# A change to a kernel

A Trainium2 kernel in raw Bass. Each change is traced through the code before it is run; then its result is given, and at the end why.

## The inputs

The reference program's inputs, by name, type and shape:

~~~text
x: float32 [4, 256, 256]
ctx_1024: float32 [4, 256, 128]
L0_attn_q_kernel: float32 [256, 2048]
L0_attn_k_kernel: float32 [256, 512]
L0_attn_v_kernel: float32 [256, 512]
L0_attn_out_kernel: float32 [2048, 256]
L0_xattn_Wq: float32 [128, 128]
L0_xattn_bq: float32 [128]
L0_xattn_Wk: float32 [128, 128]
L0_xattn_bk: float32 [128]
L0_ffn_shared_w1: float32 [2, 256, 176]
L0_ffn_shared_b1: float32 [2, 176]
L0_ffn_shared_w2: float32 [2, 176, 256]
L0_ffn_shared_b2: float32 [2, 256]
L0_ffn_routed_w1: float32 [16, 256, 176]
L0_ffn_routed_b1: float32 [16, 176]
L0_ffn_routed_w2: float32 [16, 176, 256]
L0_ffn_routed_b2: float32 [16, 256]
L0_ffn_centroids: float32 [16, 256]
L0_ffn_bias: float32 [16]
~~~

## The kernel

This version passes the check below. Parts that the changes do not touch are left out, as marked.

~~~python
from contextlib import ExitStack
import numpy as np
import concourse.bass as bass
from concourse import mybir
F32 = mybir.dt.float32
F32R = mybir.dt.float32r
ALU = mybir.AluOpType
ACT = mybir.ActivationFunctionType
AX = mybir.AxisListType
P = 128
B, T, C = 4, 256, 256
KC = C // P
TT = T // P
NT = B * TT
H, HK, D = 16, 4, 128
G = H // HK
W = 128
SCALE = float(1.0 / np.sqrt(D))
MASKED = -1e30
CX = 128
NS, NR, KR, FF = 2, 16, 4, 176
NE = NS + NR
F = NE * FF
NC = -(-F // P)
LAST = F - (NC - 1) * P
GB = 16
EPS = 1e-5
THETA = 10000.0
# ... lines 29 to 49 stand in the diff
    return NROPE * b + ROPES.index(s) + 1
def split_count(b, s):
    return NSPLIT * b + SPLITS.index(s) + 1
def head_count(b, h):
    return H * b + h + 1 + AHEAD
# ... lines 55 to 70 left out
def decoder_layer(nc, x, ctx_in, wq, wk, wv, wo, xwq, xbq, xwk, xbk, sw1, sb1, sw2, sb2,
                  rw1, rb1, rw2, rb2, cent, gbias, cos_c, sin_c, mask_c, ident_c, out, gates_d):
    es = ExitStack()
    with es:
        def sb(name, shape, dt=F32, where=es):
            return where.enter_context(nc.sbuf_tensor(name, shape, dt))
        def sem(name):
            return es.enter_context(nc.semaphore(name))
        bank = [es.enter_context(nc.psum_tensor(f"bank{i}", [P, HALF], F32)) for i in range(8)]
        proj_bank, score_bank, prob_bank = bank[0:2], bank[2:4], bank[4:6]
# ... lines 81 to 86 stand in the diff
        ln_std = sb("ln_std", [P, NT])
        ln_rstd = sb("ln_rstd", [P, NT])
        att = ExitStack()
        stage = sb("stage", [P, 4, 1024], F32, att)
        wq_hi = sb("wq_hi", [P, KC, H * D], F32R, att)
        wq_lo = sb("wq_lo", [P, KC, H * D], F32R, att)
        wk_hi = sb("wk_hi", [P, KC, HK * D], F32R, att)
        wk_lo = sb("wk_lo", [P, KC, HK * D], F32R, att)
        wv_hi = sb("wv_hi", [P, KC, HK * D], F32R, att)
        wv_lo = sb("wv_lo", [P, KC, HK * D], F32R, att)
        wo_hi = sb("wo_hi", [P, H, C], F32R, att)
        wo_lo = sb("wo_lo", [P, H, C], F32R, att)
# ... lines 99 to 112 left out
        top = sb("top", [P, 2, 2], F32, att)
        ntop = sb("ntop", [P, 2, 2], F32, att)
        probs = sb("probs", [P, RING, 3 * W], F32, att)
# ... lines 116 to 121 stand in the diff
        oT_lo = sb("oT_lo", [P, 2, HALF], F32R, att)
        att.close()
# ... lines 124 to 141 stand in the diff
        x2T = sb("x2T", [P, KC, N])
        x2T_hi = sb("x2T_hi", [P, KC, N], F32R)
        x2T_lo = sb("x2T_lo", [P, KC, N], F32R)
# ... lines 145 to 170 left out
        ld_ident, ld_tables, ld_res = sem("ld_ident"), sem("ld_tables"), sem("ld_res")
        ld_xb = sem("ld_xb")
        ld_stage = [sem(f"ld_stage{i}") for i in range(4)]
        w_hi, w_lo = sem("w_hi"), sem("w_lo")
        projected, emptied = sem("projected"), sem("emptied")
        swap_done, rope_mul, rope_add = sem("swap_done"), sem("rope_mul"), sem("rope_add")
        split_hi = sem("split_hi")
        scored, score_read, top_done = sem("scored"), sem("score_read"), sem("top_done")
        exp_done, rsum_done, norm_done = sem("exp_done"), sem("rsum_done"), sem("norm_done")
        turned, pT_hi_done, pT_done = sem("turned"), sem("pT_hi_done"), sem("pT_done")
        pv_done, oT_hi_done, oT_done = sem("pv_done"), sem("oT_hi_done"), sem("oT_done")
        attn_done, res_done = sem("attn_done"), sem("res_done")
        ld_ctx, ld_w1, ld_w2, ld_small = sem("ld_ctx"), sem("ld_w1"), sem("ld_w2"), sem("ld_small")
# ... lines 184 to 194 left out
        wq_v = wq.rearrange("(k p) n -> p k n", p=P)
        wk_v = wk.rearrange("(k p) n -> p k n", p=P)
        wv_v = wv.rearrange("(k p) n -> p k n", p=P)
        wo_v = wo.rearrange("(h p) n -> p h n", p=P)
        ctx_v = ctx_in.rearrange("b (t p) c -> p (b t) c", p=P)
# ... lines 200 to 210 stand in the diff
        @block.sync
        def _(sp):
            sp.dma_start(ident[:], ident_c).then_inc(ld_ident, 16)
            sp.dma_start(xb[:], x[0].rearrange("(t p) c -> p t c", p=P)).then_inc(ld_xb, 16)
            for n in range(4):
                sp.dma_start(stage_view(n), PIECES[n][0]).then_inc(ld_stage[n % 4], 16)
                if n == 0:
# ... lines 218 to 223 stand in the diff
            sp.dma_start(res[:], x_tiles).then_inc(ld_res, 16)
# ... lines 225 to 231 stand in the diff
            for k in range(KC):
                sp.dma_start(w1_v[:, k, 0:NS], s1[:, k]).then_inc(ld_w1, 16)
                sp.dma_start(w1_v[:, k, NS:NE], r1[:, k]).then_inc(ld_w1, 16)
# ... lines 235 to 241 left out
            sp.dma_start(w2_raw[0:part, full, :], s2[full * P:SF]).then_inc(ld_w2, 16)
            sp.dma_start(w2_raw[part:P, full, :], r2[0:first]).then_inc(ld_w2, 16)
            sp.dma_start(w2_raw[:, full + 1:NC - 1, :],
# ... lines 245 to 255 stand in the diff
            sp.dma_start(b2_rows[NR:NR + NS, :], sb2).then_inc(ld_small, 16)
            sp.wait_ge(dve, place("dve", "b1 cleared"))
            s_b, r_b = sb1.rearrange("e f -> (e f)"), rb1.rearrange("e f -> (e f)")
# ... lines 259 to 288 left out
            sp.wait_ge(stored, 16 * NT)
        @block.tensor
        def _(e):
# ... lines 292 to 295 left out
            def slot(b, s):
                n, kind, j = SLOTS.index(s), s[0], int(s[1])
                o = proj_bank[n % 2]
                if not (isinstance(b, int) and b == 0 and n < 2):
                    e.wait_ge(emptied, slot_count(b, s) - 2)
                if kind == "x":
                    e.wait_ge(ld_xb, 16 * (b + 1))
# ... lines 303 to 316 stand in the diff
                            f = slice((2 * j + a) * D, (2 * j + a + 1) * D)
                            mm = three(o[:, a * T:(a + 1) * T], wh[:, k, f], wl[:, k, f],
                                       xT_hi[:, k, :], xT_lo[:, k, :], k == 0, k == KC - 1)
                mm.then_inc(projected, 1)
            def score(b, h):
                s = h // 2
                e.wait_ge(rope_add, rope_count(b, f"q{s}"))
                e.wait_ge(score_read, head_count(b, h - 2))
                q = queryT[:, s % 4, h % 2, :]
                o = score_bank[h % 2]
                nc.tensor.matmul(o[:, 0:W], q[:, 0:W], keyT[:, h // G, 0:W], start=True, stop=True)
# ... lines 328 to 333 stand in the diff
                    mm = nc.tensor.transpose(prob_bank[h % 2][:, k * W:(k + 1) * W],
# ... lines 335 to 343 stand in the diff
                for kind in kinds:
                    t = 0 if kind < 2 else 1
                    mm = three(pv_bank[:], v_hi[:, t, f], v_lo[:, t, f],
                               pT_hi[:, g % 2, kind, :, :].rearrange("p a q -> p (a q)"),
                               pT_lo[:, g % 2, kind, :, :].rearrange("p a q -> p (a q)"),
                               kind == kinds[0], kind == kinds[-1])
                mm.then_inc(pv_done, 1)
# ... lines 351 to 357 stand in the diff
                    mm = three(attn_bank[:, blk * C:(blk + 1) * C], oT_hi[:, blk, q], oT_lo[:, blk, q],
                               wo_hi[:, G * g + a, :], wo_lo[:, G * g + a, :],
                               g == 0 and blk == 0 and a == 0, g == HK - 1 and a == G - 1,
# ... lines 361 to 389 stand in the diff
                n[0] += 1
# ... lines 391 to 427 stand in the diff
                    for t in range(TT):
                        mm = nc.tensor.transpose(bank[b][:, k * T + t * P:k * T + (t + 1) * P],
                                                 x1[:, TT * b + t, k * P:(k + 1) * P], ident[:])
                step(mm, f"x1T {b}")
            for b in range(B):
                after("act", f"x1T {b}"), after("act", f"attT {b}")
                for t in range(TT):
                    for k in range(KC):
                        mm = nc.tensor.matmul(bank[4 + b][:, t * T:(t + 1) * T], x1T[:, b, k, t * P:(t + 1) * P],
# ... lines 437 to 443 left out
            mm = nc.tensor.transpose(bank[0][:, 64:64 + NC], b1_rows[:], ident[0:NC, 0:NC])
# ... lines 445 to 515 left out
        def _(e):
            def piece(n):
                e.wait_ge(ld_stage[n % 4], 16 * (n // 4 + 1))
                nc.scalar.copy(PIECES[n][1], stage_view(n)).then_inc(w_hi, 1)
            def slot(b, s):
                n, kind, j = SLOTS.index(s), s[0], int(s[1])
                o = proj_bank[n % 2]
                e.wait_ge(projected, slot_count(b, s))
                if kind == "x":
                    nc.scalar.copy(xT_hi[:, j, :], o[:, 0:T]).then_inc(split_hi, 1)
                elif kind == "v":
                    nc.scalar.copy(v_hi[:, j, :], o[:]).then_inc(split_hi, 1)
                else:
                    r = ROPES.index(s)
                    if not (isinstance(b, int) and b == 0 and r < 2):
                        e.wait_ge(rope_mul, rope_count(b, s) - 2)
                    half = D // 2
                    nc.scalar.copy(swapped[0:half, r % 2, :], o[half:D, :])
                    nc.scalar.copy(swapped[half:D, r % 2, :], o[0:half, :]).then_inc(swap_done, 1)
            def softmax_exp(b, h):
                u, w = h % 2, h % RING
                e.wait_ge(top_done, head_count(b, h))
                e.wait_ge(norm_done, head_count(b, h - RING))
                nc.scalar.activation(probs[:, w, 0:W], scores[:, u, 0:W], ACT.Exp, bias=ntop[:, u, 0:1],
                                     scale=SCALE, accum_out=psums[:, w, 0:1])
                nc.scalar.activation(probs[:, w, W:3 * W], scores[:, u, W:3 * W], ACT.Exp, bias=ntop[:, u, 1:2],
                                     scale=SCALE, accum_out=psums[:, w, 1:2]).then_inc(exp_done, 1)
            def probs_hi(b, h):
                e.wait_ge(turned, head_count(b, h))
                nc.scalar.copy(pT_hi[:, (h // G) % 2, :, h % G, :],
                               prob_bank[h % 2][:, 0:3 * W].rearrange("p (k q) -> p k q", k=3)).then_inc(pT_hi_done, 1)
# ... lines 547 to 581 stand in the diff
                n[0] += 1
                ins.then_inc(act, 1)
            def after(name):
# ... lines 585 to 607 stand in the diff
                after(f"x1T {b}")
                step(nc.scalar.copy(x1T[:, b, :, :].rearrange("p k r -> p (k r)"), bank[b][:]), f"x1T {b}")
# ... lines 610 to 619 left out
            def split_w1(c, par, n=P):
                nc.scalar.copy(w1_hi[:, par, :, 0:n], w1_raw[:, :, bass.ds(c * P, n)]).then_inc(w1_hi_done, 1)
            def split_w2(c, par, n=P):
                nc.scalar.copy(w2_hi[0:n, par, :], w2_raw[0:n, bass.ds(c, 1), :].rearrange("p a c -> p (a c)")).then_inc(w2_hi_done, 1)
            def relu(c, par, h, n=P):
                e.wait_ge(z_done, 2 * c + h + 1)
                e.sem_inc(act_passed, 1)
                nc.scalar.activation(hid[0:n, par, h * HALF:(h + 1) * HALF], bank[2 * par + h][0:n, :], ACT.Relu,
                                     bias=b1_cols[0:n, bass.ds(c, 1)]).then_inc(relu_done, 1)
# ... lines 629 to 657 left out
        def _(e):
            low = lambda o, full, hi: nc.vector.tensor_tensor(o, full, hi.bitcast(F32), ALU.subtract)
            def piece(n):
                e.wait_ge(w_hi, n + 1)
                low(PIECES[n][2], stage_view(n), PIECES[n][1]).then_inc(w_lo, 1)
            def slot(b, s):
                n, kind, j = SLOTS.index(s), s[0], int(s[1])
                o = proj_bank[n % 2]
                if kind in "xv":
                    e.wait_ge(split_hi, split_count(b, s))
                    if kind == "x":
                        low(xT_lo[:, j, :], o[:, 0:T], xT_hi[:, j, :]).then_inc(emptied, 1)
                    else:
# ... lines 671 to 676 stand in the diff
                nc.vector.tensor_tensor(by_cos[:, r % 2, :], o[:], cos_t[:], ALU.mult).then_inc(emptied, 1)
                nc.vector.tensor_tensor(by_sin[:, r % 2, :], swapped[:, r % 2, :], sin_t[:], ALU.mult).then_inc(rope_mul, 1)
            def mask_and_top(b, h):
                u = h % 2
                e.wait_ge(scored, H * b + h + 1)
                e.wait_ge(exp_done, head_count(b, h - 2))
                e.sem_inc(dve_passed, 1)
                o = score_bank[u]
                nc.vector.tensor_tensor_reduce(scores[:, u, 0:W], o[:, 0:W], mask[:, W:2 * W], 1.0, NEVER,
                                               ALU.add, ALU.max, top[:, u, 0:1])
                nc.vector.tensor_tensor_reduce(scores[:, u, W:3 * W], o[:, W:3 * W], mask[:], 1.0, NEVER,
                                               ALU.add, ALU.max, top[:, u, 1:2]).then_inc(score_read, 1)
                e.wait_ge(score_read, head_count(b, h))
                nc.vector.tensor_scalar(ntop[:, u, :], top[:, u, :], -SCALE, None, ALU.mult).then_inc(top_done, 1)
            def recip(b, h):
                e.wait_ge(exp_done, head_count(b, h))
                nc.vector.reciprocal(rsums[:, h % RING, :], psums[:, h % RING, :]).then_inc(rsum_done, 1)
            def probs_lo(b, h):
                e.wait_ge(pT_hi_done, head_count(b, h))
                g = (h // G) % 2
                low(pT_lo[:, g, :, h % G, :], prob_bank[h % 2][:, 0:3 * W].rearrange("p (k q) -> p k q", k=3),
                    pT_hi[:, g, :, h % G, :]).then_inc(pT_done, 1)
# ... lines 699 to 742 stand in the diff
                n[0] += 1
                ins.then_inc(dve, 1)
            def after(name):
                e.wait_ge(pe, place("pe", name))
            def after_act(name):
# ... lines 748 to 753 stand in the diff
                settle()
                for t in tiles:
# ... lines 756 to 760 left out
            def ln_apply(dst, src, which, tiles, tag):
# ... lines 762 to 765 left out
                for t in tiles:
                    step(nc.vector.tensor_scalar(dst[:, t, :], src[:, t, :], ln_mv[:, t, 0:1], ln_rstd[:, t:t + 1],
                                                 ALU.subtract, ALU.mult), f"x{which} {t}")
# ... lines 769 to 791 stand in the diff
                tiles = slice(TT * b, TT * (b + 1))
                step(nc.vector.tensor_tensor(res[:, tiles, :], bank[4 + b][:].rearrange("p (t c) -> p t c", t=TT),
# ... lines 794 to 872 left out
        def _(e):
            def slot(b, s):
                if s[0] not in "kq":
                    return
                r, j = ROPES.index(s), int(s[1])
                o = keyT[:, 2 * j:2 * j + 2, :] if s[0] == "k" else queryT[:, j % 4, :, :]
                e.wait_ge(rope_mul, rope_count(b, s))
                nc.gpsimd.tensor_tensor(o.rearrange("p a t -> p (a t)"), by_cos[:, r % 2, :], by_sin[:, r % 2, :],
                                        ALU.add).then_inc(rope_add, 1)
            def normalise(b, h):
                u = h % RING
                e.wait_ge(rsum_done, head_count(b, h))
                e.wait_ge(turned, head_count(b, h - RING))
                e.sem_inc(pool_passed, 1)
# ... lines 887 to 908 stand in the diff
                                        w1_hi[:, par, :, 0:n].bitcast(F32), ALU.subtract).then_inc(w1_done, 1)
            def low_w2(c, par, n=P):
# ... lines 911 to 915 left out
            with e.Fori(0, (NC - 3) // 2) as cc:
                for par in range(2):
                    low_w1(2 * cc + par + 2, par)
# ... lines 919 to 933 stand in the diff
       "gates", "gatesT", "yT 0", "yT 1"]
    + [n for q in range(2) for n in [f"yres {u}" for u in range(2 * q, 2 * q + 2)] + [f"{w} 3 {t}" for w in ("stats", "aggr") for t in range(4 * q, 4 * q + 4)] + [f"var 3 {q}"]]
# ... lines 936 to 941 left out
def kernel(**inputs):
# ... lines 943 to 948 left out
    for name, a in [(n, inputs[n]) for n in _INS] + list(consts.items()):
        a = np.ascontiguousarray(a)
        arrays[f"in_{name}"] = a
        args.append(nc.dram_tensor(f"in_{name}", a.shape, mybir.dt.from_np(a.dtype), kind="ExternalInput").ap())
# ... lines 953 to 957 left out
~~~

## The check

Each version is built for the chip and then run in the instruction-level simulator with its race detector on. The run must end, and the outputs must be finite and agree with the reference within bounds. A version can fail by a data race, a semaphore race, a deadlock, NaN or inf, wrong values, a read of memory that it has not written, or a refusal by the build. The simulator fills memory that was never written with NaN and refuses most reads of bytes that still belong to an earlier tile. The race detector takes semaphore waits and drains, with what follows from them, as order. Queue order serves between TensorE's matmuls and transposes, except in the row-tile case below; on another engine it does not order a compute instruction's write after an earlier compute instruction's read, whatever the distance. It also counts as data races, when nothing orders them, two engines on one PSUM bank and 32-partition quadrant, reads included; two matmuls from different row tiles of one tiling mode into one bank and quadrant; and two Pool instructions in which different Q7 cores both read or both write the same 16 partitions, the cores being counted from each operand's start partition. A wait on an engine's compute instruction covers its earlier compute instructions. Most reads of SBUF or PSUM bytes last written under another tensor's name are refused, padding included.

## Change 1, to the kernel above

~~~diff
--- before.py
+++ after.py
@@ -29,21 +29,60 @@
 N = B * T
 HALF = 512
 NEVER = -3e38
-SLOTS = ["x0", "x1", "k0", "k1", "q0", "q1", "v0", "v1", "q2", "q3", "q4", "q5", "q6", "q7"]
+SLOT_AT = {"x0": -6, "x1": -6, "k0": -4, "q0": -3, "q1": -2.25, "q2": -1.5, "q3": 0.75, "q4": 2.25, "k1": 3.5,
+           "q5": 4.25, "v0": 6, "v1": 6.75, "q6": 7.75, "q7": 8.5}
+SLOTS = sorted(SLOT_AT, key=lambda s: SLOT_AT[s])
 NSLOT = len(SLOTS)
 ROPES = [s for s in SLOTS if s[0] in "kq"]
 NROPE = len(ROPES)
 SPLITS = [s for s in SLOTS if s[0] in "xv"]
 NSPLIT = len(SPLITS)
-STEP_SLOTS = {0: ["q2"], 2: ["q3"], 4: ["q4"], 6: ["q5"], 8: ["q6"], 10: ["q7"]}
-NEXT_SLOTS = {12: ["x0"], 13: ["x1"], 16: ["k0"], 17: ["k1"], 18: ["q0"], 19: ["q1"], 21: ["v0"], 22: ["v1"]}
-LAG = 3
-STEPS = H + LAG + 4
-RING = 4
+WINDOW = -6
+RING = 2
 AHEAD = RING
-def due(i, lag):
-    g, rest = divmod(i - lag, G)
-    return g if rest == 0 and 0 <= g < HK else None
+WORK_AT = {
+    "pe": {"slot": 0, "score": 0, "turn": 3.5, "values0": 8.25, "values1": 9.5, "out0": 10.5, "out1": 13},
+    "act": {"slot": 0, "exp": 1, "probs_hi": 3, "heads_hi0": 7.75, "heads_hi1": 9},
+    "dve": {"slot": 0, "top": -0.5, "recip": 1, "probs_lo": 3.25, "heads_lo0": 8, "heads_lo1": 9.25,
+            "residual": 24.5},
+    "pool": {"slot": 0, "normalise": 0.25},
+}
+PIECE_NAMES = ["k", "q0", "q1", "q2", "v", "q3", "o0", "o1", "o2", "o3"]
+PIECE_AT = dict(zip(PIECE_NAMES, (-5.9, -5.0, -3.1, 0.5, 2.5, 5.0, 6.0, 7.0, 8.0, 9.0)))
+ONCE_AT = {
+    "pe": {"ctx turned": -5.5, "ctx projected": -3.5, "energy 0": -1.2, "energy 1": -1.1, "energy 2": -0.4,
+           "energy 3": -0.3, "attT 0": 1.2, "attT 1": 1.4, "attT 2": 2.1, "attT 3": 2.3},
+    "act": {"ctx turned": -4.9, "ctx projected": -3, "e_exp 0": -0.2, "e_exp 1": -0.1, "e_exp 2": 0.6,
+            "e_exp 3": 0.7, "attT 0": 2.0, "attT 1": 2.2, "attT 2": 2.9, "attT 3": 3.1},
+    "dve": {"ctx turned": -4.9, "ctx projected": -3, "e_top 0": -0.8, "e_top 1": -0.7, "e_top 2": -0.1,
+            "e_top 3": 0.1, "e_norm 0": 0.8, "e_norm 1": 0.9, "e_norm 2": 1.5, "e_norm 3": 1.6},
+    "pool": {},
+}
+def window_order(engine):
+    events = []
+    for work, lag in WORK_AT[engine].items():
+        if work == "slot":
+            events += [(SLOT_AT[s] + lag, work, s) for s in SLOTS if engine != "pool" or s in ROPES]
+        elif work == "residual":
+            events.append((lag, work, 0))
+        elif work[-1] in "01":
+            events += [(G * g + lag, work, g) for g in range(HK)]
+        else:
+            events += [(h + lag, work, h) for h in range(H)]
+    turns = [(WINDOW + (at - WINDOW) % H, int((at - WINDOW) // H), work, of) for at, work, of in events]
+    assert all(window in (0, 1) for _, window, _, _ in turns), engine
+    turns += [(at, "once", name, 0) for name, at in ONCE_AT[engine].items()]
+    if engine in ("act", "dve"):
+        turns += [(at, "once", "piece", PIECE_NAMES.index(name)) for name, at in PIECE_AT.items()]
+    return [(window, work, of) for _, window, work, of in sorted(turns, key=lambda e: e[0])]
+def take_turn(engine, b, windows, doers):
+    for window, work, of in window_order(engine):
+        if window not in windows:
+            continue
+        if window == "once":
+            doers["once"](work, of)
+        else:
+            doers[work](b - window, of)
 def slot_count(b, s):
     return NSLOT * b + SLOTS.index(s) + 1
 def rope_count(b, s):
@@ -81,6 +120,7 @@
         pv_bank, attn_bank = bank[6], bank[7]
         ident = sb("ident", [P, P])
         res = sb("res", [P, NT, C])
+        attT = sb("attT", [P, B, KC, T])
         ln_stats = sb("ln_stats", [P, NT, 6])
         ln_mv = sb("ln_mv", [P, NT, 2])
         ln_var = sb("ln_var", [P, NT])
@@ -116,6 +156,19 @@
         psums = sb("psums", [P, RING, 2], F32, att)
         rsums = sb("rsums", [P, RING, 2], F32, att)
         nprobs = sb("nprobs", [P, RING, 3 * W], F32, att)
+        cross = ExitStack()
+        ctx_sb = sb("ctx_sb", [P, NT, CX], F32, cross)
+        xw = sb("xw", [P, 2, CX], F32, cross)
+        xb_cols = sb("xb_cols", [P, 2], F32, cross)
+        ctxT = sb("ctxT", [P, N], F32, cross)
+        xwT = sb("xwT", [P, 2, D], F32, cross)
+        xqT = sb("xqT", [P, N], F32, cross)
+        xkT = sb("xkT", [P, N], F32, cross)
+        e_ntop = sb("e_ntop", [P, B, 2], F32, cross)
+        e_exp = sb("e_exp", [P, B, 2, T], F32, cross)
+        e_sum = sb("e_sum", [P, B, 2], F32, cross)
+        e_rsum = sb("e_rsum", [P, B, 2], F32, cross)
+        cross.close()
         pT_hi = sb("pT_hi", [P, 2, 3, G, W], F32R, att)
         pT_lo = sb("pT_lo", [P, 2, 3, G, W], F32R, att)
         oT_hi = sb("oT_hi", [P, 2, HALF], F32R, att)
@@ -124,18 +177,6 @@
         w1_raw = sb("w1_raw", [P, KC, F])
         w2_raw = sb("w2_raw", [P, NC, C])
         assert KC * F + NC * C <= 4096 + 2 * KC * (H + 2 * HK) * D
-        ctx_sb = sb("ctx_sb", [P, NT, CX])
-        xw = sb("xw", [P, 2, CX])
-        xb_cols = sb("xb_cols", [P, 2])
-        ctxT = sb("ctxT", [P, N])
-        xwT = sb("xwT", [P, 2, D])
-        xqT = sb("xqT", [P, N])
-        xkT = sb("xkT", [P, N])
-        e_ntop = sb("e_ntop", [P, B, 2])
-        e_exp = sb("e_exp", [P, B, 2, T])
-        e_sum = sb("e_sum", [P, B, 2])
-        e_rsum = sb("e_rsum", [P, B, 2])
-        attT = sb("attT", [P, B, KC, T])
         x1 = sb("x1", [P, NT, C])
         x1T = sb("x1T", [P, B, KC, T])
         x2 = sb("x2", [P, NT, C])
@@ -200,11 +241,14 @@
         out_v = out.rearrange("b (t p) c -> p (b t) c", p=P)
         def heads4(t, j):
             return t[:, :, j * HALF:(j + 1) * HALF]
-        PIECES = [(wk_v, wk_hi[:], wk_lo[:], KC), (wv_v, wv_hi[:], wv_lo[:], KC)]
-        PIECES += [(heads4(wq_v, j), heads4(wq_hi, j), heads4(wq_lo, j), KC) for j in range(4)]
-        PIECES += [(wo_v[:, 4 * j:4 * j + 4, :], wo_hi[:, 4 * j:4 * j + 4, :],
-                    wo_lo[:, 4 * j:4 * j + 4, :], 4) for j in range(4)]
-        K_PIECE, V_PIECE, Q_PIECE, O_PIECE = 0, 1, 2, 6
+        by_name = {"k": (wk_v, wk_hi[:], wk_lo[:], KC), "v": (wv_v, wv_hi[:], wv_lo[:], KC)}
+        for j in range(4):
+            by_name[f"q{j}"] = (heads4(wq_v, j), heads4(wq_hi, j), heads4(wq_lo, j), KC)
+            by_name[f"o{j}"] = (wo_v[:, 4 * j:4 * j + 4, :], wo_hi[:, 4 * j:4 * j + 4, :],
+                                wo_lo[:, 4 * j:4 * j + 4, :], 4)
+        PIECES = [by_name[name] for name in PIECE_NAMES]
+        def piece_count(name):
+            return PIECE_NAMES.index(name) + 1
         def stage_view(n):
             return stage[:, n % 4, :].rearrange("p (k n) -> p k n", k=PIECES[n][3])
         block = es.enter_context(nc.Block())
@@ -218,6 +262,12 @@
                     sp.dma_start(cos_t[:], cos_c).then_inc(ld_tables, 16)
                     sp.dma_start(sin_t[:], sin_c).then_inc(ld_tables, 16)
                     sp.dma_start(mask[:], mask_c).then_inc(ld_tables, 16)
+                    sp.dma_start(xw[:, 0, :], xwq).then_inc(ld_ctx, 16)
+                    sp.dma_start(xw[:, 1, :], xwk).then_inc(ld_ctx, 16)
+                    sp.dma_start(xb_cols[:, 0:1], xbq.rearrange("(d a) -> d a", a=1)).then_inc(ld_ctx, 16)
+                    sp.dma_start(xb_cols[:, 1:2], xbk.rearrange("(d a) -> d a", a=1)).then_inc(ld_ctx, 16)
+                if n == 1:
+                    sp.dma_start(ctx_sb[:], ctx_v).then_inc(ld_ctx, 16)
             for n in range(4, len(PIECES)):
                 sp.wait_ge(w_lo, n - 3)
                 sp.dma_start(stage_view(n), PIECES[n][0]).then_inc(ld_stage[n % 4], 16)
@@ -225,7 +275,7 @@
             with sp.Fori(0, B - 1) as b:
                 sp.wait_ge(projected, slot_count(b, "x1"))
                 sp.dma_start(xb[:], x[bass.ds(b + 1, 1)].rearrange("a (t p) c -> p (a t) c", p=P)).then_inc(ld_xb, 16)
-            sp.wait_ge(projected, slot_count(B - 1, "q7"))
+            sp.wait_ge(projected, slot_count(B - 1, SLOTS[-1]))
             s1 = sw1.rearrange("e (k p) f -> p k e f", p=P)
             r1 = rw1.rearrange("e (k p) f -> p k e f", p=P)
             w1_v = w1_raw[:].rearrange("p k (e f) -> p k e f", f=FF)
@@ -245,11 +295,6 @@
                          r2[first:first + mid * P].rearrange("(n p) c -> p n c", p=P)).then_inc(ld_w2, 16)
             sp.dma_start(w2_raw[0:LAST, NC - 1, :], r2[first + mid * P:NR * FF]).then_inc(ld_w2, 16)
             sp.wait_ge(res_done, B + 1)
-            sp.dma_start(ctx_sb[:], ctx_v).then_inc(ld_ctx, 16)
-            sp.dma_start(xw[:, 0, :], xwq).then_inc(ld_ctx, 16)
-            sp.dma_start(xw[:, 1, :], xwk).then_inc(ld_ctx, 16)
-            sp.dma_start(xb_cols[:, 0:1], xbq.rearrange("(d a) -> d a", a=1)).then_inc(ld_ctx, 16)
-            sp.dma_start(xb_cols[:, 1:2], xbk.rearrange("(d a) -> d a", a=1)).then_inc(ld_ctx, 16)
             sp.dma_start(cent_sb[:], cent).then_inc(ld_small, 16)
             sp.dma_start(gbias_sb[:], gbias.rearrange("(a n) -> a n", a=1).broadcast_to((P, NR))).then_inc(ld_small, 16)
             sp.dma_start(b2_rows[0:NR, :], rb2).then_inc(ld_small, 16)
@@ -303,14 +348,14 @@
                     for t in range(TT):
                         mm = nc.tensor.transpose(o[:, t * P:(t + 1) * P], xb[:, t, j * P:(j + 1) * P], ident[:])
                 elif kind == "v":
-                    e.wait_ge(w_lo, V_PIECE + 1)
+                    e.wait_ge(w_lo, piece_count("v"))
                     for k in range(KC):
                         tok = slice(j * P, (j + 1) * P)
                         mm = three(o[:], xT_hi[:, k, tok], xT_lo[:, k, tok], wv_hi[:, k, :], wv_lo[:, k, :],
                                    k == 0, k == KC - 1)
                 else:
                     wh, wl = (wk_hi, wk_lo) if kind == "k" else (wq_hi, wq_lo)
-                    e.wait_ge(w_lo, K_PIECE + 1 if kind == "k" else Q_PIECE + j // 2 + 1)
+                    e.wait_ge(w_lo, piece_count("k" if kind == "k" else f"q{j // 2}"))
                     e.wait_ge(emptied, slot_count(b, "x1"))
                     for a in range(2):
                         for k in range(KC):
@@ -328,6 +373,8 @@
                 nc.tensor.matmul(o[:, W:3 * W], q[:, W:2 * W], keyT[:, h // G, :],
                                  start=True, stop=True).then_inc(scored, 1)
             def turn(b, h):
+                if isinstance(b, int) and b == 0 and h == 0:
+                    after("act", "attT 3")
                 e.wait_ge(norm_done, head_count(b, h))
                 e.wait_ge(pT_done, head_count(b, h - 2))
                 for k in range(3):
@@ -335,9 +382,8 @@
                                              nprobs[:, h % RING, k * W:(k + 1) * W], ident[:])
                 mm.then_inc(turned, 1)
             def values(b, g, blk):
-                if blk == 0:
-                    e.wait_ge(pT_done, head_count(b, G * g + G - 1))
-                    e.wait_ge(emptied, slot_count(b, "v1"))
+                e.wait_ge(pT_done, head_count(b, G * g + G - 1))
+                e.wait_ge(emptied, slot_count(b, "v1"))
                 e.wait_ge(oT_done, pv_count(b, g, blk) - 1)
                 f = slice(g * D, (g + 1) * D)
                 kinds = [0] if blk == 0 else [1, 2]
@@ -351,7 +397,7 @@
             def project_out(b, g, blk):
                 if g == 0 and blk == 0:
                     e.wait_ge(res_done, b + 1)
-                e.wait_ge(w_lo, O_PIECE + g + 1)
+                e.wait_ge(w_lo, piece_count(f"o{g}"))
                 e.wait_ge(oT_done, pv_count(b, g, blk))
                 for a in range(G):
                     q = slice(a * W, (a + 1) * W)
@@ -361,29 +407,6 @@
                                skip_group_check=True)
                 if g == HK - 1 and blk == 1:
                     mm.then_inc(attn_done, 1)
-            def batch(b, more):
-                for i in range(STEPS):
-                    if i < H:
-                        score(b, i)
-                    for s in STEP_SLOTS.get(i, []):
-                        slot(b, s)
-                    if more:
-                        for s in NEXT_SLOTS.get(i, []):
-                            slot(b + 1, s)
-                    if LAG <= i < H + LAG:
-                        turn(b, i - LAG)
-                    for blk in range(2):
-                        if (g := due(i, LAG + 4 + blk)) is not None:
-                            values(b, g, blk)
-                    for blk in range(2):
-                        if (g := due(i, LAG + 6 + blk)) is not None:
-                            project_out(b, g, blk)
-            e.wait_ge(ld_ident, 16)
-            for s in SLOTS[:8]:
-                slot(0, s)
-            with e.Fori(0, B - 1) as b:
-                batch(b, True)
-            batch(B - 1, False)
             n = [0]
             def step(mm, name):
                 assert ORDER["pe"][n[0]] == name, (ORDER["pe"][n[0]], name)
@@ -391,37 +414,48 @@
                 mm.then_inc(pe, 1)
             def after(engine, name):
                 e.wait_ge({'act': act, 'dve': dve}[engine], place(engine, name))
-            e.wait_ge(ld_ctx, 16 * 5)
+            def once(work, of):
+                if work == "ctx turned":
+                    e.wait_ge(ld_ctx, 16 * 5)
+                    for a in range(2):
+                        mm = nc.tensor.transpose(bank[3][:, a * D:(a + 1) * D], xw[:, a, :], ident[:])
+                    step(mm, "xwT")
+                    for h in range(2):
+                        for t in range(4):
+                            mm = nc.tensor.transpose(bank[6 + h][:, t * P:(t + 1) * P], ctx_sb[:, 4 * h + t, :], ident[:])
+                        step(mm, f"ctxT {h}")
+                elif work == "ctx projected":
+                    after("act", "ctxT 0"), after("dve", "ctxT 1")
+                    for a in range(2):
+                        for h in range(2):
+                            mm = nc.tensor.matmul(bank[4 + 2 * a + h][:], xwT[:, a, :], ctxT[:, h * HALF:(h + 1) * HALF],
+                                                  start=True, stop=True)
+                            step(mm, f"xp {a} {h}")
+                elif work[:-2] == "energy":
+                    c = int(work[-1])
+                    after("act", "xqT 1"), after("dve", "xkT 1")
+                    for t in range(TT):
+                        r = slice(c * T + t * P, c * T + (t + 1) * P)
+                        mm = nc.tensor.matmul(bank[4 + c][:, t * T:(t + 1) * T], xqT[:, r],
+                                              xkT[:, c * T:(c + 1) * T], start=True, stop=True)
+                    step(mm, work)
+                else:
+                    c = int(work[-1])
+                    after("dve", f"e_norm {c}")
+                    for k in range(KC):
+                        for t in range(TT):
+                            mm = nc.tensor.transpose(bank[4 + c][:, k * T + t * P:k * T + (t + 1) * P],
+                                                     e_exp[:, c, t, k * P:(k + 1) * P], ident[:])
+                    step(mm, work)
+            doers = {"slot": slot, "score": score, "turn": turn, "once": once,
+                     "values0": lambda b, g: values(b, g, 0), "values1": lambda b, g: values(b, g, 1),
+                     "out0": lambda b, g: project_out(b, g, 0), "out1": lambda b, g: project_out(b, g, 1)}
+            e.wait_ge(ld_ident, 16)
+            take_turn("pe", 0, (0, "once"), doers)
+            with e.Fori(1, B) as b:
+                take_turn("pe", b, (0, 1), doers)
+            take_turn("pe", B, (1,), doers)
             e.wait_ge(res_done, B + 1)
-            for h in range(2):
-                for t in range(4):
-                    mm = nc.tensor.transpose(bank[2 + h][:, t * P:(t + 1) * P], ctx_sb[:, 4 * h + t, :], ident[:])
-                step(mm, f"ctxT {h}")
-            for a in range(2):
-                mm = nc.tensor.transpose(bank[0][:, a * D:(a + 1) * D], xw[:, a, :], ident[:])
-            step(mm, "xwT")
-            after("act", "ctxT 0"), after("act", "xwT"), after("dve", "ctxT 1")
-            for a in range(2):
-                for h in range(2):
-                    o = bank[[0, 1, 4, 5][2 * a + h]]
-                    mm = nc.tensor.matmul(o[:], xwT[:, a, :], ctxT[:, h * HALF:(h + 1) * HALF], start=True, stop=True)
-                    step(mm, f"xp {a} {h}")
-            after("act", "xqT 1"), after("dve", "xkT 1")
-            E_BANK = [2, 3, 0, 1]
-            for b in range(B):
-                for t in range(TT):
-                    r = slice(b * T + t * P, b * T + (t + 1) * P)
-                    mm = nc.tensor.matmul(bank[E_BANK[b]][:, t * T:(t + 1) * T], xqT[:, r],
-                                          xkT[:, b * T:(b + 1) * T], start=True, stop=True)
-                step(mm, f"energy {b}")
-            for b in range(B):
-                after("dve", f"e_norm {b}")
-                o = bank[[4, 5, 6, 7][b]]
-                for k in range(KC):
-                    for t in range(TT):
-                        mm = nc.tensor.transpose(o[:, k * T + t * P:k * T + (t + 1) * P],
-                                                 e_exp[:, b, t, k * P:(k + 1) * P], ident[:])
-                step(mm, f"attT {b}")
             for b in range(B):
                 after("dve", f"x1 {2 * b + 1}")
                 for k in range(KC):
@@ -547,35 +581,6 @@
             def heads_hi(b, g, blk):
                 e.wait_ge(pv_done, pv_count(b, g, blk))
                 nc.scalar.copy(oT_hi[:, blk, :], pv_bank[:]).then_inc(oT_hi_done, 1)
-            def batch(b, more):
-                for i in range(STEPS):
-                    if i < H:
-                        softmax_exp(b, i)
-                    for s in STEP_SLOTS.get(i, []):
-                        slot(b, s)
-                    if more:
-                        for s in NEXT_SLOTS.get(i, []):
-                            slot(b + 1, s)
-                    if LAG <= i < H + LAG:
-                        probs_hi(b, i - LAG)
-                    for blk in range(2):
-                        if (g := due(i, LAG + 4 + blk)) is not None:
-                            heads_hi(b, g, blk)
-            e.sem_inc(exp_done, AHEAD)
-            e.sem_inc(pT_hi_done, AHEAD)
-            e.sem_inc(oT_hi_done, 1)
-            e.sem_inc(pv_done, 1)
-            slot(0, "x0"), slot(0, "x1")
-            piece(0)
-            piece(1)
-            piece(2)
-            for s in SLOTS[2:8]:
-                slot(0, s)
-            for m in range(3, len(PIECES)):
-                piece(m)
-            with e.Fori(0, B - 1) as b:
-                batch(b, True)
-            batch(B - 1, False)
             n = [0]
             def step(ins, name):
                 assert ORDER["act"][n[0]] == name, (ORDER["act"][n[0]], name)
@@ -585,23 +590,40 @@
                 e.wait_ge(pe, place("pe", name))
             def after_dve(name):
                 e.wait_ge(dve, place("dve", name))
-            after("ctxT 0")
-            step(nc.scalar.copy(ctxT[:, 0:HALF], bank[2][:]), "ctxT 0")
-            after("xwT")
-            step(nc.scalar.copy(xwT[:].rearrange("p a d -> p (a d)"), bank[0][:, 0:2 * D]), "xwT")
-            for h in range(2):
-                after(f"xp 0 {h}")
-                step(nc.scalar.activation(xqT[:, h * HALF:(h + 1) * HALF], bank[h][:], ACT.Identity,
-                                          bias=xb_cols[:, 0:1]), f"xqT {h}")
-            for b in range(B):
-                after_dve(f"e_top {b}")
-                for t in range(TT):
-                    ins = nc.scalar.activation(e_exp[:, b, t, :], bank[[2, 3, 0, 1][b]][:, t * T:(t + 1) * T], ACT.Exp,
-                                               bias=e_ntop[:, b, t:t + 1], accum_out=e_sum[:, b, t:t + 1])
-                step(ins, f"e_exp {b}")
-            for b in range(B):
-                after(f"attT {b}")
-                step(nc.scalar.copy(attT[:, b, :, :].rearrange("p k r -> p (k r)"), bank[4 + b][:]), f"attT {b}")
+            def once(work, of):
+                if work == "piece":
+                    piece(of)
+                elif work == "ctx turned":
+                    after("xwT")
+                    step(nc.scalar.copy(xwT[:].rearrange("p a d -> p (a d)"), bank[3][:, 0:2 * D]), "xwT")
+                    after("ctxT 0")
+                    step(nc.scalar.copy(ctxT[:, 0:HALF], bank[6][:]), "ctxT 0")
+                elif work == "ctx projected":
+                    for h in range(2):
+                        after(f"xp 0 {h}")
+                        step(nc.scalar.activation(xqT[:, h * HALF:(h + 1) * HALF], bank[4 + h][:], ACT.Identity,
+                                                  bias=xb_cols[:, 0:1]), f"xqT {h}")
+                elif work[:-2] == "e_exp":
+                    c = int(work[-1])
+                    after_dve(f"e_top {c}")
+                    for t in range(TT):
+                        ins = nc.scalar.activation(e_exp[:, c, t, :], bank[4 + c][:, t * T:(t + 1) * T], ACT.Exp,
+                                                   bias=e_ntop[:, c, t:t + 1], accum_out=e_sum[:, c, t:t + 1])
+                    step(ins, work)
+                else:
+                    c = int(work[-1])
+                    after(work)
+                    step(nc.scalar.copy(attT[:, c, :, :].rearrange("p k r -> p (k r)"), bank[4 + c][:]), work)
+            for s in (exp_done, pT_hi_done):
+                e.sem_inc(s, AHEAD)
+            for s in (oT_hi_done, pv_done):
+                e.sem_inc(s, 1)
+            doers = {"slot": slot, "exp": softmax_exp, "probs_hi": probs_hi, "once": once,
+                     "heads_hi0": lambda b, g: heads_hi(b, g, 0), "heads_hi1": lambda b, g: heads_hi(b, g, 1)}
+            take_turn("act", 0, (0, "once"), doers)
+            with e.Fori(1, B) as b:
+                take_turn("act", b, (0, 1), doers)
+            take_turn("act", B, (1,), doers)
             after_dve("var 1")
             step(nc.scalar.activation(ln_std[:], ln_var[:], ACT.Sqrt), "std 1")
             for b in range(B):
@@ -671,6 +693,8 @@
                         low(v_lo[:, j, :], o[:], v_hi[:, j, :]).then_inc(emptied, 1)
                     return
                 r = ROPES.index(s)
+                if isinstance(b, int) and b == 0 and r == 0:
+                    e.wait_ge(ld_tables, 48)
                 e.wait_ge(swap_done, rope_count(b, s))
                 if not (isinstance(b, int) and b == 0 and r < 2):
                     e.wait_ge(rope_add, rope_count(b, s) - 2)
@@ -699,44 +723,10 @@
             def heads_lo(b, g, blk):
                 e.wait_ge(oT_hi_done, pv_count(b, g, blk))
                 low(oT_lo[:, blk, :], pv_bank[:], oT_hi[:, blk, :]).then_inc(oT_done, 1)
-            def residual(b):
+            def residual(b, _):
                 e.wait_ge(attn_done, b + 1)
                 r = res[:, bass.ds(b * TT, TT), :]
                 nc.vector.tensor_tensor(r, attn_bank[:].rearrange("p (t c) -> p t c", t=TT), r, ALU.add).then_inc(res_done, 1)
-            def batch(b, more):
-                for i in range(STEPS):
-                    if i < H:
-                        mask_and_top(b, i)
-                    if 1 <= i < H + 1:
-                        recip(b, i - 1)
-                    for s in STEP_SLOTS.get(i, []):
-                        slot(b, s)
-                    if more:
-                        for s in NEXT_SLOTS.get(i, []):
-                            slot(b + 1, s)
-                    if LAG <= i < H + LAG:
-                        probs_lo(b, i - LAG)
-                    for blk in range(2):
-                        if (g := due(i, LAG + 4 + blk)) is not None:
-                            heads_lo(b, g, blk)
-                residual(b)
-            for s in (score_read, top_done, rsum_done, pT_done):
-                e.sem_inc(s, AHEAD)
-            for s in (oT_done, res_done):
-                e.sem_inc(s, 1)
-            slot(0, "x0"), slot(0, "x1")
-            piece(0)
-            piece(1)
-            piece(2)
-            e.wait_ge(ld_tables, 48)
-            for s in SLOTS[2:8]:
-                slot(0, s)
-            for m in range(3, len(PIECES)):
-                piece(m)
-            e.wait_ge(ld_res, 16)
-            with e.Fori(0, B - 1) as b:
-                batch(b, True)
-            batch(B - 1, False)
             n = [0]
             def step(ins, name):
                 assert ORDER["dve"][n[0]] == name, (ORDER["dve"][n[0]], name)
@@ -748,6 +738,43 @@
                 e.wait_ge(act, place("act", name))
             def settle():
                 e.wait_ge(dve, n[0])
+            def once(work, of):
+                if work == "piece":
+                    piece(of)
+                elif work == "ctx turned":
+                    after("ctxT 1")
+                    step(nc.vector.tensor_copy(ctxT[:, HALF:N], bank[7][:]), "ctxT 1")
+                elif work == "ctx projected":
+                    for h in range(2):
+                        after(f"xp 1 {h}")
+                        step(nc.vector.tensor_scalar(xkT[:, h * HALF:(h + 1) * HALF], bank[6 + h][:], xb_cols[:, 1:2], None,
+                                                     ALU.add), f"xkT {h}")
+                elif work[:-2] == "e_top":
+                    c = int(work[-1])
+                    after(f"energy {c}")
+                    step(nc.vector.tensor_reduce(e_ntop[:, c, :], bank[4 + c][:].rearrange("p (t s) -> p t s", t=TT),
+                                                 AX.X, ALU.max, negate=True), work)
+                else:
+                    c = int(work[-1])
+                    after_act(f"e_exp {c}")
+                    step(nc.vector.reciprocal(e_rsum[:, c, :], e_sum[:, c, :]), f"e_rsum {c}")
+                    settle()
+                    for t in range(TT):
+                        ins = nc.vector.tensor_scalar(e_exp[:, c, t, :], e_exp[:, c, t, :], e_rsum[:, c, t:t + 1], None,
+                                                      ALU.mult)
+                    step(ins, work)
+            for s in (score_read, top_done, rsum_done, pT_done):
+                e.sem_inc(s, AHEAD)
+            for s in (oT_done, res_done):
+                e.sem_inc(s, 1)
+            doers = {"slot": slot, "top": mask_and_top, "recip": recip, "probs_lo": probs_lo, "once": once,
+                     "heads_lo0": lambda b, g: heads_lo(b, g, 0), "heads_lo1": lambda b, g: heads_lo(b, g, 1),
+                     "residual": residual}
+            take_turn("dve", 0, (0, "once"), doers)
+            e.wait_ge(ld_res, 16)
+            with e.Fori(1, B) as b:
+                take_turn("dve", b, (0, 1), doers)
+            take_turn("dve", B, (1,), doers)
             def ln_sums(src, which, tiles, tag):
                 for t in tiles:
                     step(nc.vector.bn_stats(ln_stats[:, t, :], src[:, t, :]), f"stats {which} {t}")
@@ -769,23 +796,6 @@
             e.wait_ge(res_done, B + 1)
             step(nc.vector.memset(b1_rows[:], 0.0), "b1 cleared")
             ln_sums(res, 1, range(NT), "1")
-            after("ctxT 1")
-            step(nc.vector.tensor_copy(ctxT[:, HALF:N], bank[3][:]), "ctxT 1")
-            for h in range(2):
-                after(f"xp 1 {h}")
-                step(nc.vector.tensor_scalar(xkT[:, h * HALF:(h + 1) * HALF], bank[4 + h][:], xb_cols[:, 1:2], None,
-                                             ALU.add), f"xkT {h}")
-            for b in range(B):
-                after(f"energy {b}")
-                step(nc.vector.tensor_reduce(e_ntop[:, b, :], bank[[2, 3, 0, 1][b]][:].rearrange("p (t s) -> p t s", t=TT),
-                                             AX.X, ALU.max, negate=True), f"e_top {b}")
-            for b in range(B):
-                after_act(f"e_exp {b}")
-                step(nc.vector.reciprocal(e_rsum[:, b, :], e_sum[:, b, :]), f"e_rsum {b}")
-                settle()
-                for t in range(TT):
-                    ins = nc.vector.tensor_scalar(e_exp[:, b, t, :], e_exp[:, b, t, :], e_rsum[:, b, t:t + 1], None, ALU.mult)
-                step(ins, f"e_norm {b}")
             ln_apply(x1, res, 1, range(NT), "1")
             for b in range(B):
                 after(f"xm {b}")
@@ -887,22 +897,13 @@
                 nc.gpsimd.tensor_scalar(nprobs[:, u, 0:W], probs[:, u, 0:W], rsums[:, u, 0:1], 1.0, ALU.mult, ALU.mult)
                 nc.gpsimd.tensor_scalar(nprobs[:, u, W:3 * W], probs[:, u, W:3 * W], rsums[:, u, 1:2], 1.0,
                                         ALU.mult, ALU.mult).then_inc(norm_done, 1)
-            def batch(b, more):
-                for i in range(STEPS):
-                    if 1 <= i < H + 1:
-                        normalise(b, i - 1)
-                    for s in STEP_SLOTS.get(i, []):
-                        slot(b, s)
-                    if more:
-                        for s in NEXT_SLOTS.get(i, []):
-                            slot(b + 1, s)
-            e.sem_inc(norm_done, AHEAD)
-            e.sem_inc(turned, AHEAD)
-            for s in SLOTS[2:8]:
-                slot(0, s)
-            with e.Fori(0, B - 1) as b:
-                batch(b, True)
-            batch(B - 1, False)
+            for s in (norm_done, turned):
+                e.sem_inc(s, AHEAD)
+            doers = {"slot": slot, "normalise": normalise, "once": None}
+            take_turn("pool", 0, (0,), doers)
+            with e.Fori(1, B) as b:
+                take_turn("pool", b, (0, 1), doers)
+            take_turn("pool", B, (1,), doers)
             def low_w1(c, par, n=P):
                 e.wait_ge(w1_hi_done, c + 1)
                 nc.gpsimd.tensor_tensor(w1_lo[:, par, :, 0:n], w1_raw[:, :, bass.ds(c * P, n)],
@@ -919,15 +920,19 @@
                     low_w2(2 * cc + par + 2, par)
             low_w1(NC - 1, 0, LAST)
             low_w2(NC - 1, 0, LAST)
+def once_order(engine, steps):
+    return [n for w in sorted(ONCE_AT[engine], key=ONCE_AT[engine].get) for n in steps.get(w, [w])]
 ORDER = {
-    "pe": ["ctxT 0", "ctxT 1", "xwT"] + [f"xp {a} {h}" for a in range(2) for h in range(2)]
-    + [f"{w} {b}" for w in ("energy", "attT", "x1T", "xm") for b in range(B)] + ["smallT"]
+    "pe": once_order("pe", {"ctx turned": ["xwT", "ctxT 0", "ctxT 1"],
+                            "ctx projected": [f"xp {a} {h}" for a in range(2) for h in range(2)]})
+    + [f"{w} {b}" for w in ("x1T", "xm") for b in range(B)] + ["smallT"]
     + [f"x2T {b}" for b in range(B)] + ["router", "gatesT"] + [f"y {u}" for u in range(NT // 2)],
-    "act": ["ctxT 0", "xwT", "xqT 0", "xqT 1"] + [f"e_exp {b}" for b in range(B)] + [f"attT {b}" for b in range(B)]
+    "act": once_order("act", {"ctx turned": ["xwT", "ctxT 0"], "ctx projected": ["xqT 0", "xqT 1"]})
     + ["std 1"] + [f"x1T {b}" for b in range(B)] + ["smallT", "std 2"] + [f"x2T {b}" for b in range(B)]
     + ["sig", "yT 0", "yT 1", "std 3 0", "std 3 1"],
-    "dve": ["b1 cleared"] + [f"{w} 1 {t}" for w in ("stats", "aggr") for t in range(NT)] + ["var 1", "ctxT 1", "xkT 0", "xkT 1"]
-    + [f"e_top {b}" for b in range(B)] + [f"{w} {b}" for b in range(B) for w in ("e_rsum", "e_norm")]
+    "dve": once_order("dve", {"ctx turned": ["ctxT 1"], "ctx projected": ["xkT 0", "xkT 1"],
+                              **{f"e_norm {b}": [f"e_rsum {b}", f"e_norm {b}"] for b in range(B)}})
+    + ["b1 cleared"] + [f"{w} 1 {t}" for w in ("stats", "aggr") for t in range(NT)] + ["var 1"]
     + ["rstd 1"] + [f"x1 {t}" for t in range(NT)] + [f"xres {b}" for b in range(B)] + ["gates ready"]
     + [f"{w} 2 {t}" for w in ("stats", "aggr") for t in range(NT)] + ["var 2", "rstd 2"] + [f"x2 {t}" for t in range(NT)]
     + ["x2T_hi 0", "x2T_hi 1", "x2T_lo", "choice", "best", "best four", "taken", "chosen", "open", "gate sum", "gate clip", "gate rsum",
~~~

### Trace

1. Hunks in order.
 - Constants: `SLOTS` is sorted by `SLOT_AT`; `RING` goes 4 to 2; `WORK_AT`, `ONCE_AT`, `window_order` and `take_turn` replace `batch`.
 - SBUF: `attT` moves ahead of `att`; the `cross` tensors are allocated after `nprobs` and closed before `pT_hi`; the old cross tensors after `att` go.
 - `PIECES` is reordered, with `piece_count`.
 - SP: the five ctx loads move to n = 0 and n = 1.
 - PE: `turn(0, 0)` gains `after("act", "attT 3")`; `values` waits in both blocks; the cross steps move into `once`, on banks 3 to 7.
 - ACT, DVE: `once` interleaves pieces and cross steps; the `ld_tables` wait moves into `slot`. Pool uses `take_turn`.
 - `ORDER` is rebuilt with `once_order`.

2. Space and aliasing. The `cross` bytes per partition are 4096 + 1024 + 8 + 4096 + 1024 + 4096 + 4096 + 32 + 8192 + 32 + 32 = 26728. `pT_hi` and `pT_lo` take 12288 each, and `oT_hi` and `oT_lo` 4096 each, 32768 in all, so the overlay raises no peak. `attT` adds 8192 and the smaller ring removes 6144 + 32. The attention total has left-out lines and cannot be formed; its growth is about 2 KiB. Can `pT_hi` be written while `e_exp` is live? ACT's `probs_hi` waits `turned`, and PE's first `turn` waits for ACT `attT 3`, itself behind the PE transposes that read `e_exp`. That guard keeps the data apart; whether it can be satisfied is left to step 7.

3. Windows. `WINDOW` is -6, so positions -6 up to 10 are window 0 and 10 up to 26 are window 1. `out1` for g = 3 sits at 12 + 13 = 25 and maps to 9, window 1. The residual at 24.5 maps to 8.5, window 1. The assertion holds. Pool's `"once": None` is never called, as its `ONCE_AT` is empty.

4. Slots. The order is x0, x1, k0, q0, q1, q2, q3, q4, k1, q5, v0, v1, q6, q7, so `ROPES` has q4 as 6 and k1 as 7. Can `score(b, 8)` read `keyT` of k1 too early, having waited only for q4? PE runs `turn(b, 4)` at 7.5, before score 8 at 8. It waits `norm_done` of head 4, and Pool runs `normalise(4)` at 4.25 after slot k1 at 3.5. That wait covers the earlier Pool add. Next-batch k0 at 12 is projected on PE after scores 0 to 7, so its write to `keyT[:, 0:2]` is ordered too. `queryT` of q4 is projected at 2.25, after scores 0 and 1.

5. Banks of the cross work. `xwT` is in bank 3 and `ctxT` in 6 and 7. PE "ctx projected" waits `ctxT 0`, which follows `xwT` on ACT, and DVE `ctxT 1`; it then writes banks 4 to 7. Energies write 4 to 7 after `xqT 1` and `xkT 1`. `attT c` rewrites bank 4 + c after `e_norm c`, which follows `e_exp c` and `e_top c`. The PSUM rule in the Trainium skill, that two engines must not touch one bank and quadrant together, is met by these waits.

6. First trips for progress. PE: x0, x1, ctx turned (-5.5), k0, ctx projected (-3.5), q0, q1, q2, energies 0 to 3, score 0 (0), q3 (0.75), score 1 (1), attT 0 (1.2), attT 1 (1.4), score 2 (2), attT 2 (2.1), q4 (2.25), attT 3 (2.3), score 3 (3), k1 (3.5), turn 0 (3.5).
 SP issues all five ctx DMAs without a wait on compute, so `ld_ctx` reaches 80. DVE top 0 at -0.5 waits for PE score 0, and nothing PE must pass first depends on it. DVE top 2 at 1.5 precedes `e_norm 2`, but its score 2 precedes `attT 2` on PE. Its `exp_done` target is `head_count(0, 0)` = 3, given by exp 0. Every step through PE `attT 3` can run.

7. Does ACT reach `attT 3` before it needs PE's first turn? ACT entries near there: exp 1 (2), attT 0 (2.0), attT 1 (2.2), q4 (2.25), piece v (2.5), attT 2 (2.9), exp 2 (3), probs_hi 0 (3), attT 3 (3.1). `"probs_hi": 3` gives head 0 position 0 + 3 = 3; `ONCE_AT` gives `"attT 3": 3.1`. The sort key is the position alone, so `probs_hi(0, 0)` is emitted first.
 `probs_hi(0, 0)` executes `e.wait_ge(turned, head_count(b, h))`, target 0 + 0 + 1 + 2 = 3. Pool supplies `e.sem_inc(turned, AHEAD)`, which is 2. The third increment comes only from `mm.then_inc(turned, 1)` in PE's `turn(0, 0)`.

8. Can PE make that increment? `take_turn("pe", 0, (0, "once"), doers)` passes integer b = 0 and head 0 at 3.5 is window 0, so `isinstance(b, int) and b == 0 and h == 0` is true. PE waits `act` for `place("act", "attT 3")`. `once_order` sorts ACT's names by position, making `attT 3` the last once step. `place` is left out, but `settle` waits on the number of steps done, and an `after` that did not include its named step would not protect the bank reads it is used for. The target therefore includes `attT 3`. On ACT that step stands behind the `probs_hi(0, 0)` wait. Before it, `act` has only the steps through `attT 2`; `piece`, `slot` and `softmax_exp` increment other semaphores.
 The circle is complete: ACT waits `turned` 3, PE waits ACT's `attT 3`, and ACT's stream cannot pass its own wait.

9. Remaining places. Pieces load with `w_lo` at least n - 3, and each of four stage slots is reused only after its low part is done. `piece_count` gives q4 and q5 piece "q2", ready from 0.5. v0 of the next batch at 22 follows `values` g = 3 at 20.25 and 21.5. DVE's first rope slot keeps the `ld_tables` 48 wait. No earlier fault appears in these lines.

10. Weighing. The cycle between ACT's `probs_hi(0, 0)` and PE's `turn(0, 0)` depends on no timing and arises in the first window. No race was found ahead of it, and the space growth is small. The forecast is a deadlock, with the engines stopped at the first head's transposed probabilities.

Verdict before the run: it deadlocks (chance of passing: 3 in 100).

### Result

The version deadlocked.

~~~text
DeadlockException: Deadlock detected!
simulate(): machine quiescent with 8 timeline(s) still parked — deadlock:
  Core 0: ACT waits for PE, PE waits for ACT.
  The program has branches, so an instruction said to be still to come may never run.
  Core 0: ACT is stuck at I-1732 (TensorCopy, kernel.py:579): turned (Sem122) is 2 and must be >= 3. PE I-367 (Matmult, kernel.py:381) would add 1, but comes 3 instructions after I-364, where PE is stuck; 31 more instructions would add to it.
  Core 0: PE is stuck at I-364 (EventSemaphore, just before kernel.py:381): act_step (Sem135) is 11 and must be >= 12. ACT I-1734 (TensorCopy, kernel.py:616) would add 1, but comes 1 instruction after I-1732, where ACT is stuck; 16 more instructions would add to it.
  Core 0: SP is stuck at I-77 (DMACopy, kernel.py:273): w_lo (Sem109) is 5 and must be >= 6. DVE I-2446 (TensorTensor, kernel.py:681) would add 1, but comes 22 instructions after I-2416, where DVE is stuck; 4 more instructions would add to it.
  Core 0: PL is stuck at I-3241 (EventSemaphore, just before kernel.py:897): turned (Sem122) is 2 and must be >= 3. PE I-367 (Matmult, kernel.py:381) would add 1, but comes 3 instructions after I-364, where PE is stuck; 31 more instructions would add to it.
  Core 0: DVE is stuck at I-2416 (TensorTensor, kernel.py:681): pT_hi_done (Sem123) is 2 and must be >= 3. ACT I-1732 (TensorCopy, kernel.py:579) would add 1, but ACT is stuck at it; 31 more instructions would add to it.
~~~

## Trying a fix

Steps 7 and 8 found this circle: ACT at `probs_hi` has `turned` 2 of 3, PE before `turn` has `act_step` 11 of 12. ACT's `attT 3` must precede position 3; moving its 3.1 keeps the overlay guard. SP, Pool and DVE only follow.

~~~diff
--- before.py
+++ after.py
@@ -54,5 +54,5 @@
            "energy 3": -0.3, "attT 0": 1.2, "attT 1": 1.4, "attT 2": 2.1, "attT 3": 2.3},
     "act": {"ctx turned": -4.9, "ctx projected": -3, "e_exp 0": -0.2, "e_exp 1": -0.1, "e_exp 2": 0.6,
-            "e_exp 3": 0.7, "attT 0": 2.0, "attT 1": 2.2, "attT 2": 2.9, "attT 3": 3.1},
+            "e_exp 3": 0.7, "attT 0": 2.0, "attT 1": 2.2, "attT 2": 2.9, "attT 3": 2.95},
     "dve": {"ctx turned": -4.9, "ctx projected": -3, "e_top 0": -0.8, "e_top 1": -0.7, "e_top 2": -0.1,
             "e_top 3": 0.1, "e_norm 0": 0.8, "e_norm 1": 0.9, "e_norm 2": 1.5, "e_norm 3": 1.6},
~~~

At 2.95 ACT copies `attT 3` before `exp` 2 and `probs_hi` 0. PE's transposes at 2.3 need DVE's `e_norm 3` at 1.6, which needs only ACT's `e_exp 3` at 0.7, so no new circle closes. `attT 3` stays ACT's last once step, and no space changes. The risk is a hidden fault in the later windows, whose waits with `RING` at 2 appear satisfiable. Chance of passing: 84 in 100.

The patched version passed the check.

The run confirms that `attT 3` at 2.95 cures the deadlock, giving up no wait and leaving the overlay of the `cross` tensors as it was; nothing was run on a chip. "needs only ACT's `e_exp 3`" is too narrow: on DVE, `top` for head 2 at 1.5 also precedes `e_norm 3` and waits for PE's score 2.

## Why change 1 failed

The deciding rule is that an engine cannot pass its own unmet wait, so the work that a guard waits for has to stand ahead of any wait on the guarded work. The Trainium skill's page on hangs lists unsatisfiable semaphore waits as a cause, and its PSUM page calls the ScalarE queue strict FIFO, so a chip would hang too (not run). Before the change the attention loop ran ahead of all context work, and `turn` had no such guard.

The trace in hindsight. The forecast was right. Step 7 decided it by sorting ACT's positions, and step 8 closed the circle from PE's side. Step 2 names the wrong pair: if tensors lie in allocation order, `e_exp` starts about 18,500 bytes into the overlay, past the 12288 of `pT_hi`, so `pT_lo` and `oT_hi` lie over it. The guard covers those as well, since both are written only after the first `turn`. In step 4, 6 and 7 are the `rope_count` values of q4 and k1 for batch 0; their indices in `ROPES` are 5 and 6. Step 8 rested partly on `place`, whose body is left out, and inferred that the target includes `attT 3`; the message settles this. It also bears out step 6, since PE gets as far as the wait before `turn(0, 0)`. The space total that step 2 could not form was no obstacle, since the kernel was built and simulated. The patched version passed, so the check found no second fault behind the circle.

To carry over. When a schedule table interleaves one-time work with a pipeline and a new guard makes one engine wait for a one-time step of another, check that the other engine's sorted stream issues that step before its first wait that only the guarded work can meet, directly or through a further engine.
